# Finer-grained hand-off of the q/k split between ScalarE and VectorE, per-bank output waits in the TensorE projections, and a reordered VectorE step in a pre-norm graph attention kernel

A Trainium2 kernel in raw Bass, reviewed for correctness before it was run.

## The reference

~~~python
import numpy as np
import jax
import jax.numpy as jnp
def _softmax(x, axis=-1):
    return jax.nn.softmax(x, axis=axis)
def _gelu(x):
    return jax.nn.gelu(x, approximate=True)
def _silu(x):
    return jax.nn.silu(x)
def _sigmoid(x):
    return jax.nn.sigmoid(x)
def _layernorm(x, axis=-1, eps=1e-05):
    m = jnp.mean(x, axis=axis, keepdims=True)
    v = jnp.var(x, axis=axis, keepdims=True)
    return (x - m) / jnp.sqrt(v + eps)
def _scatter_add(tgt, idx, src, axis=0):
    return tgt.at[idx].add(src)
def _segment_sum(src, seg, n):
    return jax.ops.segment_sum(src, seg, n)
kernel_name = 'mk_adj_preln_d1_adj_r2_c2107b'
def setup_inputs(seed: int=0):
    np.random.seed(seed)
    _w = jnp.asarray
    def _rec_inputs():
        import jax
        import jax.numpy as jnp
        _gk = jax.random.key(seed)
        x = -0.0001538 + 1 * jax.random.normal(jax.random.fold_in(_gk, 1), (128, 128, 384), jnp.float32)
        _a = jax.random.bernoulli(jax.random.fold_in(_gk, 2), 0.03125, (128, 128, 128))
        _a = jnp.logical_or(_a, jnp.eye(128, dtype=bool))
        adj = _a
        return (x, adj)
    x, adj = _rec_inputs()
    def _L0_gnn_setup():
        import jax, jax.numpy as jnp
        import numpy as np
        B, S, H = (4, 1024, 384)
        NUM_HEADS = 6
        HEAD_SIZE = H // NUM_HEADS
        NEG = -9000000000000000.0
        def _heads(x):
            b, s, _ = x.shape
            return x.reshape(b, s, NUM_HEADS, HEAD_SIZE).transpose(0, 2, 1, 3)
        key = jax.random.key(seed)
        ks = jax.random.split(key, 10)
        seq_inputs = jax.random.normal(ks[0], (B, S, H), dtype=jnp.float32)
        gm = jax.random.randint(ks[1], (B, S, S), 0, 2) > 0
        graph_mask = gm | jnp.eye(S, dtype=bool)[None]
        sc = 1.0 / np.sqrt(H)
        Wq = jax.random.normal(ks[2], (H, H), dtype=jnp.float32) * sc
        bq = jnp.zeros((H,), dtype=jnp.float32)
        Wk = jax.random.normal(ks[3], (H, H), dtype=jnp.float32) * sc
        bk = jnp.zeros((H,), dtype=jnp.float32)
        Wv = jax.random.normal(ks[4], (H, H), dtype=jnp.float32) * sc
        bv = jnp.zeros((H,), dtype=jnp.float32)
        Wf = jax.random.normal(ks[5], (H, H), dtype=jnp.float32) * sc
        bf = jnp.zeros((H,), dtype=jnp.float32)
        return {'seq_inputs': seq_inputs, 'Wq': Wq, 'bq': bq, 'Wk': Wk, 'bk': bk, 'Wv': Wv, 'bv': bv, 'Wf': Wf, 'bf': bf, 'graph_mask': graph_mask}
    _L0_gnn_all = _L0_gnn_setup()
    _L0_gnn_in = {k: v for k, v in _L0_gnn_all.items() if k in ('Wq', 'bq', 'Wk', 'bk', 'Wv', 'bv', 'Wf', 'bf')}
    del _L0_gnn_all
    return {'x': x, 'adj': adj, 'L0_gnn_Wq': _L0_gnn_in['Wq'], 'L0_gnn_bq': _L0_gnn_in['bq'], 'L0_gnn_Wk': _L0_gnn_in['Wk'], 'L0_gnn_bk': _L0_gnn_in['bk'], 'L0_gnn_Wv': _L0_gnn_in['Wv'], 'L0_gnn_bv': _L0_gnn_in['bv'], 'L0_gnn_Wf': _L0_gnn_in['Wf'], 'L0_gnn_bf': _L0_gnn_in['bf']}
def reference(x, adj, L0_gnn_Wq, L0_gnn_bq, L0_gnn_Wk, L0_gnn_bk, L0_gnn_Wv, L0_gnn_bv, L0_gnn_Wf, L0_gnn_bf):
    import jax
    import jax.numpy as jnp
    def _L0_gnn_ref(seq_inputs, Wq, bq, Wk, bk, Wv, bv, Wf, bf, graph_mask):
        import jax, jax.numpy as jnp
        import numpy as np
        B, S, H = (4, 1024, 384)
        NUM_HEADS = 6
        HEAD_SIZE = H // NUM_HEADS
        NEG = -9000000000000000.0
        def _heads(x):
            b, s, _ = x.shape
            return x.reshape(b, s, NUM_HEADS, HEAD_SIZE).transpose(0, 2, 1, 3)
        q = _heads(seq_inputs @ Wq + bq)
        k = _heads(seq_inputs @ Wk + bk)
        v = _heads(seq_inputs @ Wv + bv)
        scores = jnp.einsum('bhqd,bhkd->bhqk', q, k) / np.sqrt(HEAD_SIZE)
        bias = jnp.where(graph_mask, 0.0, NEG)[:, None]
        probs = jax.nn.softmax(scores + bias, axis=-1)
        ctx = jnp.einsum('bhqk,bhkd->bhqd', probs, v)
        ctx = ctx.transpose(0, 2, 1, 3).reshape(seq_inputs.shape[0], seq_inputs.shape[1], H)
        return ctx @ Wf + bf
    h = jnp.maximum(_layernorm(x, axis=-1), 0.0)
    x = x + _L0_gnn_ref(h, L0_gnn_Wq, L0_gnn_bq, L0_gnn_Wk, L0_gnn_bk, L0_gnn_Wv, L0_gnn_bv, L0_gnn_Wf, L0_gnn_bf, adj)
    return x
_drawn_inputs = setup_inputs
def setup_inputs(seed=0):
    import zlib
    import numpy as np
    out = dict(_drawn_inputs(seed))
    spreads = {'L0_gnn_bq': (0.0, 0.67),
     'L0_gnn_bk': (0.0, 0.8),
     'L0_gnn_bv': (0.0, 0.1),
     'L0_gnn_bf': (0.0, 0.1)}
    factors = {}
    for name, (base, spread) in spreads.items():
        noise = np.random.default_rng([zlib.crc32(name.encode()), seed]).standard_normal(out[name].shape)
        drawn = base * np.exp(spread * noise) if base else spread * noise
        out[name] = jnp.asarray(drawn.astype(out[name].dtype))
    for name, factor in factors.items():
        out[name] = (out[name] * factor).astype(out[name].dtype)
    return out
~~~

## The kernel before

This version passed the check below.

~~~python
from contextlib import ExitStack
import concourse.bass as bass
from concourse import mybir
F32 = mybir.dt.float32
F32R = mybir.dt.float32r
U8 = mybir.dt.uint8
ALU = mybir.AluOpType
ACT = mybir.ActivationFunctionType
P = 128
RING = 8
GROUP = 4
LEAD_M = 11
LEAD_N = 9
LEAD_H = 8
LEAD_V = 1
LEAD_X = 4
NORM_EPS = 1e-5
MASKED = 9000000000000000.0
def bass_preln_graph_attention(nc, x, adj, Wq, bq, Wk, bk, Wv, bv, Wf, bf, out):
    B, S, H = x.shape
    C = H // P
    D = 64
    NH = H // D
    HALF = NH // 2
    ROOT = 0.125
    O_RING = 4
    V_RING = 4
    N_RING = 4
    TILES = 2 * C
    SHARE = [[0], [1, 2], [3, 4], [5]]
    TILE = [(0, 0), (0, 1), (1, 0), (0, 2), (1, 1), (1, 2)]
    assert S == P and H == C * P and C == 3 and D * NH == H and B % RING == 0
    START, FIRST = -LEAD_M, GROUP
    LOOPS = (B - LEAD_M - FIRST) // RING
    SPLIT_AT = (START + 4, START + 7, START + 8, START + 9)
    AFTER, END = FIRST + RING * LOOPS, B + 1
    with ExitStack() as ctx:
        def sb(name, shape, dt=F32):
            return ctx.enter_context(nc.sbuf_tensor(name, shape, dt))
        def psum(name, shape):
            return ctx.enter_context(nc.psum_tensor(name, shape, F32))
        def sem(name):
            return ctx.enter_context(nc.semaphore(name))
        w_hi = sb("w_hi", [P, 4, C, H], F32R)
        w_lo = sb("w_lo", [P, 4, C, H], F32R)
        bias_qk = sb("bias_qk", [P, TILES])
        bv_rows = sb("bv_rows", [P, H])
        bf_rows = sb("bf_rows", [P, H])
        ident = sb("ident", [P, P])
        minus_half = sb("minus_half", [P, 1])
        table_probe = sb("table_probe", [P, 1])
        x_in = sb("x_in", [P, RING, H])
        x_bf = sb("x_bf", [P, RING, H])
        h_rows = sb("h_rows", [P, 2, H])
        hT_hi = sb("hT_hi", [P, C, RING, P], F32R)
        hT_lo = sb("hT_lo", [P, C, RING, P], F32R)
        HI, LO = range(2)
        q_parts = sb("q_parts", [P, 2, C, 2, GROUP * P], F32R)
        k_parts = sb("k_parts", [P, 2, 2, C, GROUP, 2, P], F32R)
        adj_in = sb("adj_in", [P, 2, GROUP, P], U8)
        mask = sb("mask", [P, 2, P])
        neg_max = sb("neg_max", [P, NH])
        row_sum = sb("row_sum", [P, NH])
        inv_sum = sb("inv_sum", [P, NH])
        pieces = (V_RING * H, NH * P, NH * P, NH * P, 2 * NH * P)
        shared = sb("shared", [P, sum(pieces)])
        w_raw = shared[:, 0:4 * C * H].rearrange("p (w c n) -> p w c n", w=4, c=C)
        views = [shared[:, sum(pieces[:i]):sum(pieces[:i + 1])] for i in range(5)]
        v_rows = views[0].rearrange("p (r n) -> p r n", r=V_RING)
        neg_scores, probs, probs_n = [v.rearrange("p (h n) -> p h n", h=NH) for v in views[1:4]]
        pT = views[4].rearrange("p (r h n) -> p r h n", r=2, h=NH)
        cT_hi = sb("cT_hi", [P, 2, C, P], F32R)
        cT_lo = sb("cT_lo", [P, 2, C, P], F32R)
        out_rows = sb("out_rows", [P, O_RING, H])
        bn = sb("bn", [P, N_RING, 6])
        mean_var = sb("mean_var", [P, N_RING, 2])
        var_eps = sb("var_eps", [P, N_RING, 1])
        rstd = sb("rstd", [P, N_RING, 1])
        shift = sb("shift", [P, N_RING, 1])
        ps_sc = [psum(f"ps_sc{i}", [P, 512]) for i in range(2)]
        ps_pT = psum("ps_pT", [P, 2, 512])
        ps_ctx = psum("ps_ctx", [P, 512])
        ps_hT = psum("ps_hT", [P, 512])
        ps_v = psum("ps_v", [P, 512])
        ps_qk = psum("ps_qk", [P, 512])
        w_loaded = [sem(f"w_loaded{i}") for i in range(4)]
        b_loaded = sem("b_loaded")
        x_loaded = [sem(f"x_loaded{i}") for i in range(RING)]
        adj_loaded = [sem(f"adj_loaded{i}") for i in range(2)]
        out_stored = [sem(f"out_stored{i}") for i in range(O_RING)]
        zeroed = sem("zeroed")
        consts_ready = sem("consts_ready")
        w_hi_ready = sem("w_hi_ready")
        w_lo_ready = sem("w_lo_ready")
        bn_done = sem("bn_done")
        moments = sem("moments")
        var_ready = sem("var_ready")
        rstd_done = sem("rstd_done")
        norm_ready = sem("norm_ready")
        h_ready = sem("h_ready")
        hT_ready = sem("hT_ready")
        hT_hi_ready = sem("hT_hi_ready")
        hT_split = sem("hT_split")
        qk_ready = sem("qk_ready")
        qk_hi_ready = sem("qk_hi_ready")
        qk_drained = sem("qk_drained")
        k_zeroed = sem("k_zeroed")
        v_ready = sem("v_ready")
        v_drained = sem("v_drained")
        x_bf_ready = sem("x_bf_ready")
        mask_ready = sem("mask_ready")
        scores_ready = sem("scores_ready")
        masked = sem("masked")
        exp_done = sem("exp_done")
        inv_ready = sem("inv_ready")
        probs_ready = sem("probs_ready")
        pT_ready = sem("pT_ready")
        pT_drained = sem("pT_drained")
        ctx_ready = sem("ctx_ready")
        cT_hi_ready = sem("cT_hi_ready")
        cT_split = sem("cT_split")
        proj_ready = sem("proj_ready")
        out_ready = sem("out_ready")
        pool_passed, dve_passed = sem("pool_passed"), sem("dve_passed")
        adj_rows = adj
        W_Q, W_K, W_V, W_F = range(4)
        w_dram = [w.rearrange("(c p) n -> p c n", p=P) for w in (Wq, Wk, Wv, Wf)]
        def count(it, s, per=1, plus=0):
            return it * (RING * per) + (s * per + plus)
        def lap(it, s, ring=RING):
            return it * (RING // ring) + (s // ring + 1)
        def wait(eng, semaphore, value):
            if not isinstance(value, int) or value > 0:
                eng.wait_ge(semaphore, value)
        def held(eng, value):
            return value if isinstance(value, int) else eng.snap(value)
        def inside(it, s):
            return not isinstance(it, int) or 0 <= s < B
        def run(eng, step):
            for s in range(START, FIRST):
                step(0, s)
            with eng.Fori(0, LOOPS) as it:
                for s in range(FIRST, FIRST + RING):
                    step(it, s)
            for s in range(AFTER, END):
                step(0, s)
        def group_tiles(it, s):
            g = s // GROUP + 1
            if isinstance(it, int) and not 0 <= g < B // GROUP:
                return []
            return [(t, it * (2 * TILES) + (g * TILES + t)) for t in SHARE[s % GROUP]]
        def hT_bank(it, s):
            return ps_ctx if isinstance(it, int) and s < LEAD_H and s % 2 else ps_hT
        def second_bank(it, s):
            return ps_sc[1] if isinstance(it, int) and s < 0 else ps_v
        def k_rows(e):
            return slice(e * D, e * D + D)
        def k_zeros(group, e):
            return k_parts[k_rows(e), group % 2, :, :, :, 1 - e, :].rearrange("p a c j n -> p (a c j) n")
        def zero_k(eng, group, e):
            to = k_zeros(group, e)
            eng.tensor_scalar(to, ident[k_rows(e), None, :].broadcast_to([D, to.shape[1], P]), 0.0, None,
                              ALU.mult).then_inc(k_zeroed, 1)
        def tile_parts(it, s, t, part):
            kind, c = TILE[t]
            par = (s // GROUP + 1) % 2
            if kind == 0:
                return [(slice(0, P), q_parts[:, part, c, par, :].rearrange("p (j n) -> p j n", j=GROUP))]
            return [(k_rows(e), k_parts[k_rows(e), par, part, c, :, e, :]) for e in range(2)]
        def head_scores(h):
            return ps_sc[h // 4][:, h % 4 * P:h % 4 * P + P]
        def out_bank(s):
            return (ps_v, ps_qk)[len(SHARE[s % GROUP]) - 1]
        def tiles_before(it, s, place):
            s -= 1
            while len(SHARE[s % GROUP]) <= place:
                s -= 1
            made = s // GROUP * TILES + TILES + SHARE[s % GROUP][place] + 1
            if isinstance(it, int):
                return min(made, B // GROUP * TILES)
            return it * (2 * TILES) + made
        block = ctx.enter_context(nc.Block())
        @block.sync
        def _(sp):
            LEAD = 13
            LEAD_ADJ = 2 * GROUP
            def at(it, s):
                return held(sp, count(it, s))
            def load_x(it, s):
                if inside(it, s):
                    here = at(it, s)
                    wait(sp, x_bf_ready, count(it, s, plus=1 - RING))
                    wait(sp, h_ready, count(it, s, plus=1 - RING))
                    sp.dma_start(x_in[:, s % RING, :], x[bass.ds(here, 1), :, :].rearrange("b p n -> (b p) n")).then_inc(x_loaded[s % RING], 16)
            def load_adj(it, s):
                if inside(it, s) and s % GROUP == 0:
                    here, made = at(it, s), held(sp, count(it, s, plus=-GROUP))
                    if not isinstance(it, int):
                        sp.wait_ge(adj_loaded[s // GROUP % 2], 16)
                    wait(sp, mask_ready, made)
                    sp.dma_start(adj_in[:, s // GROUP % 2, :, :], adj_rows[:, bass.ds(here, GROUP), :]).then_inc(adj_loaded[s // GROUP % 2], 16)
            def load_w(i):
                sp.dma_start(w_raw[:, i, :, :], w_dram[i]).then_inc(w_loaded[i], 16)
            def store(it, s):
                here = at(it, s)
                wait(sp, out_ready, count(it, s, plus=1))
                sp.dma_start(out[bass.ds(here, 1), :, :].rearrange("b p n -> (b p) n"), out_rows[:, s % O_RING, :]).then_inc(out_stored[s % O_RING], 16)
            for s in range(GROUP):
                load_x(0, s)
            load_w(W_Q)
            load_x(0, GROUP)
            load_x(0, GROUP + 1)
            load_w(W_K)
            with nc.allow_non_contiguous_dma("biases, a column for each chunk of features"):
                sp.dma_start(bias_qk[:, 0:C], bq.rearrange("(c p) -> p c", p=P)).then_inc(b_loaded, 16)
                sp.dma_start(bias_qk[:, C:TILES], bk.rearrange("(c p) -> p c", p=P)).then_inc(b_loaded, 16)
            load_w(W_V)
            sp.dma_start(bv_rows[:], bv.rearrange("(a n) -> a n", a=1).broadcast_to([P, H])).then_inc(b_loaded, 16)
            sp.dma_start(bf_rows[:], bf.rearrange("(a n) -> a n", a=1).broadcast_to([P, H])).then_inc(b_loaded, 16)
            for s in range(GROUP + 2, RING):
                load_x(0, s)
            load_w(W_F)
            for s in range(LEAD_ADJ):
                load_adj(0, s)
            for s in range(RING, LEAD):
                load_x(0, s)
            loops = (B - LEAD) // RING
            with sp.Fori(0, loops) as it:
                for s in range(RING):
                    store(it, s)
                    load_x(it, s + LEAD)
                    load_adj(it, s + LEAD_ADJ)
            for s in range(RING * loops, B):
                store(0, s)
                load_x(0, s + LEAD)
                load_adj(0, s + LEAD_ADJ)
            for i in range(O_RING):
                sp.wait_ge(out_stored[i], 16 * (B // O_RING))
        @block.gpsimd
        def _(pool):
            pool.memset(ident[:], 0.0).then_inc(zeroed, 1)
            pool.memset(minus_half[:], -0.5).then_inc(consts_ready, 1)
            pool.wait_ge(zeroed, 1)
            pool.affine_select(out=ident[:], in_=ident[:], compare_op=ALU.not_equal, fill=1.0, base=0,
                               pattern=[[-1, P]], channel_multiplier=1).then_inc(consts_ready, 1)
            pool.wait_ge(consts_ready, 2)
            def norm_factors(it, s):
                if not inside(it, s):
                    return
                r = s % N_RING
                wait(pool, h_ready, count(it, s, plus=1 - N_RING))
                wait(pool, var_ready, count(it, s, plus=1))
                pool.tensor_tensor(rstd[:, r, :], var_eps[:, r, :], minus_half[:], ALU.pow).then_inc(rstd_done, 1)
                wait(pool, rstd_done, count(it, s, plus=1))
                pool.sem_inc(pool_passed)
                pool.tensor_scalar(shift[:, r, :], mean_var[:, r, 0:1], rstd[:, r, :], -1.0, ALU.mult, ALU.mult).then_inc(norm_ready, 1)
            def make_mask(it, s):
                if not inside(it, s):
                    return
                wait(pool, masked, count(it, s - 2, NH, NH))
                wait(pool, adj_loaded[s // GROUP % 2], lap(it, s) * 16)
                pool.sem_inc(pool_passed)
                pool.tensor_scalar(mask[:, s % 2, :], adj_in[:, s // GROUP % 2, s % GROUP, :], -1.0,
                                   MASKED / ROOT, ALU.add, ALU.mult).then_inc(mask_ready, 1)
            def add_bf(it, s):
                if not inside(it, s):
                    return
                if isinstance(it, int) and s == 0:
                    pool.wait_ge(b_loaded, 64)
                wait(pool, out_ready, count(it, s, plus=1 - RING))
                wait(pool, x_loaded[s % RING], lap(it, s) * 16)
                pool.tensor_tensor(x_bf[:, s % RING, :], x_in[:, s % RING, :], bf_rows[:], ALU.add).then_inc(x_bf_ready, 1)
            def normalise(it, s):
                if not inside(it, s):
                    return
                wait(pool, pT_ready, count(it, s))
                wait(pool, inv_ready, count(it, s, plus=1))
                pool.sem_inc(pool_passed)
                for h in range(NH):
                    last = pool.tensor_scalar(probs_n[:, h, :], probs[:, h, :], inv_sum[:, h:h + 1], 1.0,
                                              ALU.mult, ALU.mult)
                last.then_inc(probs_ready, 1)
            def step(it, s):
                make_mask(it, s + 1)
                add_bf(it, s + LEAD_X)
                normalise(it, s)
                norm_factors(it, s + LEAD_M)
                if isinstance(it, int) and s == SPLIT_AT[-1]:
                    for e in range(2):
                        zero_k(pool, 1, e)
                        pool.wait_ge(k_zeroed, 3 + e)
            run(pool, step)
        @block.scalar
        def _(act):
            act.wait_ge(consts_ready, 2)
            act.activation(table_probe[:], minus_half[:], ACT.Exp)
            to = k_zeros(0, 1)
            act.activation(to, ident[k_rows(1), None, :].broadcast_to([D, to.shape[1], P]), ACT.Copy, scale=0.0).then_inc(k_zeroed, 1)
            def layer_norm(it, s):
                if not inside(it, s):
                    return
                wait(act, hT_ready, count(it, s, plus=-1))
                wait(act, x_loaded[s % RING], lap(it, s) * 16)
                wait(act, norm_ready, count(it, s, plus=1))
                act.activation(h_rows[:, s % 2, :], x_in[:, s % RING, :], ACT.Relu,
                               bias=shift[:, s % N_RING, :], scale=rstd[:, s % N_RING, :]).then_inc(h_ready, 1)
            def exps(it, s):
                if not inside(it, s):
                    return
                wait(act, probs_ready, count(it, s))
                for h in range(NH):
                    wait(act, masked, count(it, s, NH, h + 1))
                    last = act.activation(probs[:, h, :], neg_scores[:, h, :], ACT.Exp,
                                          bias=neg_max[:, h:h + 1], scale=-1.0, accum_out=row_sum[:, h:h + 1])
                last.then_inc(exp_done, 1)
            def hT_to_hi(it, s):
                if not inside(it, s):
                    return
                wait(act, hT_ready, count(it, s, plus=1))
                act.activation(hT_hi[:, :, s % RING, :], hT_bank(it, s)[:, 0:H].rearrange("p (c n) -> p c n", c=C),
                               ACT.Copy).then_inc(hT_hi_ready, 1)
            def drain_qk(it, s):
                for place, (t, number) in enumerate(group_tiles(it, s)):
                    if isinstance(it, int) and number == 0:
                        act.wait_ge(b_loaded, 64)
                    wait(act, qk_ready, number + 1)
                    kind, c = TILE[t]
                    for rows, to in tile_parts(it, s, t, HI):
                        last = act.activation(to, (ps_qk, second_bank(it, s))[place][rows, :].rearrange("p (j n) -> p j n", j=GROUP),
                                              ACT.Identity, bias=bias_qk[rows, kind * C + c:kind * C + c + 1])
                    last.then_inc(qk_hi_ready, 1)
            def drain_pT(it, s):
                if not inside(it, s):
                    return
                wait(act, pT_ready, count(it, s, plus=1))
                act.activation(pT[:, s % 2, :, :].rearrange("p (b h) n -> p b (h n)", b=2), ps_pT[:, :, 0:HALF * P],
                               ACT.Copy).then_inc(pT_drained, 1)
            def step(it, s):
                exps(it, s)
                layer_norm(it, s + LEAD_N)
                drain_qk(it, s)
                hT_to_hi(it, s + LEAD_H)
                drain_pT(it, s)
                if isinstance(it, int) and s in SPLIT_AT:
                    i = SPLIT_AT.index(s)
                    act.wait_ge(w_loaded[i], 16)
                    act.activation(w_hi[:, i, :, :], w_raw[:, i, :, :], ACT.Copy).then_inc(w_hi_ready, 1)
            run(act, step)
        @block.tensor
        def _(pe):
            pe.wait_ge(consts_ready, 2)
            def three_passes(o, hi, lo, w_hi_part, w_lo_part, stationary_w=False):
                n = 0
                for c in range(C):
                    for a, w in ((hi, w_hi_part), (hi, w_lo_part), (lo, w_hi_part)):
                        lhsT, rhs = (w(c), a(c)) if stationary_w else (a(c), w(c))
                        last = pe.matmul(o, lhsT, rhs, start=(n == 0), stop=(n == 3 * C - 1))
                        n += 1
                return last
            def scores(it, s):
                if not inside(it, s):
                    return
                g = s // GROUP
                if s % GROUP == 0:
                    if isinstance(it, int) and g < 2:
                        pe.wait_ge(k_zeroed, 2 * g + 2)
                    wait(pe, qk_drained, it * (2 * TILES) + (g + 1) * TILES)
                wait(pe, masked, count(it, s, NH))
                j = (s % GROUP) * P
                for c in range(C):
                    o = ps_sc[c // 2][:, c % 2 * 2 * P:(c % 2 + 1) * 2 * P]
                    for n, (a, b) in enumerate(((HI, HI), (HI, LO), (LO, HI))):
                        last = pe.matmul(o, q_parts[:, a, c, g % 2, j:j + P], k_parts[:, g % 2, b, c, s % GROUP, :, :],
                                         start=(n == 0), stop=(n == 2))
                last.then_inc(scores_ready, 1)
            def context(it, s):
                if not inside(it, s):
                    return
                wait(pe, v_drained, count(it, s, plus=1))
                wait(pe, cT_split, count(it, s))
                wait(pe, pT_drained, count(it, s, plus=1))
                for h in range(NH):
                    o = D * (h % 2)
                    last = pe.matmul(ps_ctx[o:o + D, (h // 2) * P:(h // 2 + 1) * P],
                                     v_rows[:, s % V_RING, h * D:(h + 1) * D], pT[:, s % 2, h, :],
                                     start=True, stop=True)
                last.then_inc(ctx_ready, 1)
            def transpose_h(it, s):
                if not inside(it, s):
                    return
                wait(pe, hT_split, count(it, s - (isinstance(it, int) and s < LEAD_H)))
                wait(pe, h_ready, count(it, s, plus=1))
                for c in range(C):
                    last = pe.transpose(hT_bank(it, s)[:, c * P:(c + 1) * P], h_rows[:, s % 2, c * P:(c + 1) * P], ident[:])
                last.then_inc(hT_ready, 1)
            def project_v(it, s):
                if not inside(it, s):
                    return
                step_s = s - LEAD_V
                if isinstance(it, int) and s == 0:
                    pe.wait_ge(w_lo_ready, W_V + 1)
                wait(pe, v_drained, count(it, s))
                wait(pe, out_ready, count(it, step_s - 1))
                if not isinstance(it, int) or step_s > 1:
                    wait(pe, qk_drained, tiles_before(it, step_s, 1))
                wait(pe, hT_split, count(it, s, plus=1))
                r = s % RING
                three_passes(ps_v[:, 0:H], lambda c: hT_hi[:, c, r, :], lambda c: hT_lo[:, c, r, :],
                             lambda c: w_hi[:, W_V, c, :], lambda c: w_lo[:, W_V, c, :]).then_inc(v_ready, 1)
            def project_qk(it, s):
                g = s // GROUP + 1
                slots = slice(g % 2 * GROUP, g % 2 * GROUP + GROUP)
                for place, (t, number) in enumerate(group_tiles(it, s)):
                    if t == 0:
                        wait(pe, hT_split, count(it, g * GROUP, plus=GROUP))
                    if place and second_bank(it, s) is ps_v:
                        wait(pe, v_drained, count(it, s + LEAD_V, plus=1))
                    elif place:
                        wait(pe, qk_drained, tiles_before(it, s, 1))
                    else:
                        wait(pe, qk_drained, tiles_before(it, s, 0))
                    i, m = (W_Q, W_K)[TILE[t][0]], TILE[t][1]
                    if isinstance(it, int) and g == 0:
                        pe.wait_ge(w_lo_ready, i + 1)
                    cols = slice(m * P, (m + 1) * P)
                    three_passes((ps_qk, second_bank(it, s))[place][:, :],
                                 lambda c: hT_hi[:, c, slots, :], lambda c: hT_lo[:, c, slots, :],
                                 lambda c: w_hi[:, i, c, cols], lambda c: w_lo[:, i, c, cols],
                                 stationary_w=True).then_inc(qk_ready, 1)
            def project_out(it, s):
                if not inside(it, s):
                    return
                if isinstance(it, int) and s == 0:
                    pe.wait_ge(w_lo_ready, W_F + 1)
                tiles = group_tiles(it, s + 1)
                if len(tiles) == 2:
                    wait(pe, qk_drained, tiles[0][1] + 1)
                elif inside(it, s + 1 + LEAD_V):
                    wait(pe, v_drained, count(it, s + 1 + LEAD_V, plus=1))
                wait(pe, out_ready, count(it, s))
                wait(pe, cT_split, count(it, s, plus=1))
                r = s % 2
                three_passes(out_bank(s + 1)[:, 0:H], lambda c: cT_hi[:, r, c, :], lambda c: cT_lo[:, r, c, :],
                             lambda c: w_hi[:, W_F, c, :], lambda c: w_lo[:, W_F, c, :]).then_inc(proj_ready, 1)
            def transpose_probs(it, s):
                if not inside(it, s):
                    return
                wait(pe, pT_drained, count(it, s))
                wait(pe, probs_ready, count(it, s, plus=1))
                for h in range(NH):
                    c = (h % HALF) * P
                    last = pe.transpose(ps_pT[:, h // HALF, c:c + P], probs_n[:, h, :], ident[:])
                last.then_inc(pT_ready, 1)
            def step(it, s):
                project_v(it, s + LEAD_V)
                context(it, s - 1)
                project_qk(it, s)
                filled = len(group_tiles(it, s)) > 0
                if not filled:
                    scores(it, s + 1)
                transpose_h(it, s + LEAD_H)
                project_out(it, s - 1)
                transpose_probs(it, s)
                if filled:
                    scores(it, s + 1)
            run(pe, step)
        @block.vector
        def _(dve):
            dve.wait_ge(consts_ready, 2)
            zero_k(dve, 0, 0)
            def row_moments(it, s):
                if not inside(it, s):
                    return
                r = s % N_RING
                wait(dve, norm_ready, count(it, s, plus=1 - N_RING))
                wait(dve, x_loaded[s % RING], lap(it, s) * 16)
                dve.bn_stats(bn[:, r, :], x_in[:, s % RING, :]).then_inc(bn_done, 1)
                wait(dve, bn_done, count(it, s, plus=1))
                dve.sem_inc(dve_passed)
                dve.bn_aggr(mean_var[:, r, :], bn[:, r, :]).then_inc(moments, 1)
                wait(dve, moments, count(it, s, plus=1))
                dve.tensor_scalar(var_eps[:, r, :], mean_var[:, r, 1:2], NORM_EPS, None, ALU.add).then_inc(var_ready, 1)
            def mask_and_max(it, s):
                if not inside(it, s):
                    return
                wait(dve, mask_ready, count(it, s, plus=1))
                wait(dve, scores_ready, count(it, s, plus=1))
                dve.sem_inc(dve_passed)
                for h in range(NH):
                    dve.tensor_tensor_reduce(neg_scores[:, h, :], head_scores(h),
                                             mask[:, s % 2, :], -ROOT, 3.0e38, ALU.add, ALU.min,
                                             neg_max[:, h:h + 1]).then_inc(masked, 1)
            def split_context(it, s):
                if not inside(it, s):
                    return
                r = s % 2
                wait(dve, ctx_ready, count(it, s, plus=1))
                dve.tensor_copy(cT_hi[:, r, :, :].rearrange("p c n -> p (c n)"), ps_ctx[:, 0:H]).then_inc(cT_hi_ready, 1)
                wait(dve, cT_hi_ready, count(it, s, plus=1))
                dve.tensor_tensor(cT_lo[:, r, :, :].rearrange("p c n -> p (c n)"), ps_ctx[:, 0:H],
                                  cT_hi[:, r, :, :].bitcast(F32).rearrange("p c n -> p (c n)"),
                                  ALU.subtract).then_inc(cT_split, 1)
            def invert_sums(it, s):
                if not inside(it, s):
                    return
                wait(dve, exp_done, count(it, s, plus=1))
                dve.reciprocal(inv_sum[:], row_sum[:]).then_inc(inv_ready, 1)
            def hT_to_lo(it, s):
                if not inside(it, s):
                    return
                wait(dve, hT_hi_ready, count(it, s, plus=1))
                dve.tensor_tensor(hT_lo[:, :, s % RING, :], hT_bank(it, s)[:, 0:H].rearrange("p (c n) -> p c n", c=C),
                                  hT_hi[:, :, s % RING, :].bitcast(F32), ALU.subtract).then_inc(hT_split, 1)
            def qk_to_lo(it, s):
                for place, (t, number) in enumerate(group_tiles(it, s)):
                    wait(dve, qk_hi_ready, number + 1)
                    kind, c = TILE[t]
                    for (rows, to), (_, hi) in zip(tile_parts(it, s, t, LO), tile_parts(it, s, t, HI)):
                        last = dve.scalar_tensor_tensor(to, (ps_qk, second_bank(it, s))[place][rows, :].rearrange("p (j n) -> p j n", j=GROUP),
                                                        bias_qk[rows, kind * C + c:kind * C + c + 1], hi.bitcast(F32),
                                                        ALU.add, ALU.subtract)
                    last.then_inc(qk_drained, 1)
            def drain_v(it, s):
                if not inside(it, s):
                    return
                if isinstance(it, int) and s == 0:
                    dve.wait_ge(b_loaded, 64)
                wait(dve, v_ready, count(it, s, plus=1))
                dve.tensor_tensor(v_rows[:, s % V_RING, :], ps_v[:, 0:H], bv_rows[:], ALU.add).then_inc(v_drained, 1)
            def residual(it, s):
                if not inside(it, s):
                    return
                wait(dve, x_bf_ready, count(it, s, plus=1))
                wait(dve, out_stored[s % O_RING], (lap(it, s, O_RING) - 1) * 16)
                wait(dve, proj_ready, count(it, s, plus=1))
                dve.tensor_tensor(out_rows[:, s % O_RING, :], out_bank(s + 1)[:, 0:H], x_bf[:, s % RING, :],
                                  ALU.add).then_inc(out_ready, 1)
            def step(it, s):
                drain_v(it, s + LEAD_V)
                split_context(it, s - 1)
                invert_sums(it, s)
                qk_to_lo(it, s)
                hT_to_lo(it, s + LEAD_H)
                row_moments(it, s + LEAD_M)
                residual(it, s - 1)
                mask_and_max(it, s + 1)
                if isinstance(it, int) and s in SPLIT_AT:
                    i = SPLIT_AT.index(s)
                    dve.wait_ge(w_hi_ready, i + 1)
                    dve.tensor_tensor(w_lo[:, i, :, :], w_raw[:, i, :, :], w_hi[:, i, :, :].bitcast(F32),
                                      ALU.subtract).then_inc(w_lo_ready, 1)
            run(dve, step)
_INS = ["x", "adj", "L0_gnn_Wq", "L0_gnn_bq", "L0_gnn_Wk", "L0_gnn_bk", "L0_gnn_Wv", "L0_gnn_bv", "L0_gnn_Wf", "L0_gnn_bf"]
def kernel(**inputs):
    import numpy as _np
    import concourse.bacc as _bacc
    from concourse import mybir as _mybir
    from concourse.bass_utils import run_bass_kernel_spmd as _run
    nc = _bacc.Bacc("TRN2", target_bir_lowering=False, num_devices=1)
    arrays, args = {}, []
    for name in _INS:
        a = _np.asarray(inputs[name])
        if name == "adj":
            a = a.transpose(1, 0, 2)
        a = _np.ascontiguousarray(a)
        arrays[f"in_{name}_dram"] = a
        args.append(nc.dram_tensor(f"in_{name}_dram", a.shape, _mybir.dt.from_np(a.dtype), kind="ExternalInput").ap())
    shape = inputs["x"].shape
    args.append(nc.dram_tensor("out_0_dram", shape, _mybir.dt.from_np(_np.dtype("float32")), kind="ExternalOutput").ap())
    bass_preln_graph_attention(nc, *args)
    r = _run(nc, [arrays], core_ids=[0])
    return r.results[0]["out_0_dram"]
~~~

## The change

The change shortens the waits between engines in the software pipeline. ScalarE signals `qk_hi_ready` after each half of a k tile, so VectorE can start on the low part of the first half while ScalarE rounds the second. TensorE waits for the residual add only as far as the PSUM bank it is about to write requires: `project_v` may wait one row less, and `project_qk` gains its own wait for `ps_qk`. VectorE runs `residual` and `mask_and_max` earlier in its step, so that output and softmax work is released sooner.

~~~diff
--- before.py
+++ after.py
@@ -28,8 +28,9 @@
     N_RING = 4
     TILES = 2 * C
     SHARE = [[0], [1, 2], [3, 4], [5]]
     TILE = [(0, 0), (0, 1), (1, 0), (0, 2), (1, 1), (1, 2)]
+    HI_STEPS = sum(1 + kind for kind, _ in TILE)
     assert S == P and H == C * P and C == 3 and D * NH == H and B % RING == 0
     START, FIRST = -LEAD_M, GROUP
     LOOPS = (B - LEAD_M - FIRST) // RING
     SPLIT_AT = (START + 4, START + 7, START + 8, START + 9)
@@ -166,8 +167,10 @@
             par = (s // GROUP + 1) % 2
             if kind == 0:
                 return [(slice(0, P), q_parts[:, part, c, par, :].rearrange("p (j n) -> p j n", j=GROUP))]
             return [(k_rows(e), k_parts[k_rows(e), par, part, c, :, e, :]) for e in range(2)]
+        def hi_count(it, s, t, n):
+            return it * (2 * HI_STEPS) + ((s // GROUP + 1) * HI_STEPS + sum(1 + kind for kind, _ in TILE[:t]) + n)
         def head_scores(h):
             return ps_sc[h // 4][:, h % 4 * P:h % 4 * P + P]
         def out_bank(s):
             return (ps_v, ps_qk)[len(SHARE[s % GROUP]) - 1]
@@ -325,11 +328,10 @@
                         act.wait_ge(b_loaded, 64)
                     wait(act, qk_ready, number + 1)
                     kind, c = TILE[t]
                     for rows, to in tile_parts(it, s, t, HI):
-                        last = act.activation(to, (ps_qk, second_bank(it, s))[place][rows, :].rearrange("p (j n) -> p j n", j=GROUP),
-                                              ACT.Identity, bias=bias_qk[rows, kind * C + c:kind * C + c + 1])
-                    last.then_inc(qk_hi_ready, 1)
+                        act.activation(to, (ps_qk, second_bank(it, s))[place][rows, :].rearrange("p (j n) -> p j n", j=GROUP),
+                                       ACT.Identity, bias=bias_qk[rows, kind * C + c:kind * C + c + 1]).then_inc(qk_hi_ready, 1)
             def drain_pT(it, s):
                 if not inside(it, s):
                     return
                 wait(act, pT_ready, count(it, s, plus=1))
@@ -399,9 +401,12 @@
                 step_s = s - LEAD_V
                 if isinstance(it, int) and s == 0:
                     pe.wait_ge(w_lo_ready, W_V + 1)
                 wait(pe, v_drained, count(it, s))
-                wait(pe, out_ready, count(it, step_s - 1))
+                if out_bank(step_s) is ps_v:
+                    wait(pe, out_ready, count(it, step_s - 1))
+                else:
+                    wait(pe, out_ready, count(it, step_s - 2))
                 if not isinstance(it, int) or step_s > 1:
                     wait(pe, qk_drained, tiles_before(it, step_s, 1))
                 wait(pe, hT_split, count(it, s, plus=1))
                 r = s % RING
@@ -418,8 +423,9 @@
                     elif place:
                         wait(pe, qk_drained, tiles_before(it, s, 1))
                     else:
                         wait(pe, qk_drained, tiles_before(it, s, 0))
+                        wait(pe, out_ready, count(it, s - 1))
                     i, m = (W_Q, W_K)[TILE[t][0]], TILE[t][1]
                     if isinstance(it, int) and g == 0:
                         pe.wait_ge(w_lo_ready, i + 1)
                     cols = slice(m * P, (m + 1) * P)
@@ -512,11 +518,11 @@
                 dve.tensor_tensor(hT_lo[:, :, s % RING, :], hT_bank(it, s)[:, 0:H].rearrange("p (c n) -> p c n", c=C),
                                   hT_hi[:, :, s % RING, :].bitcast(F32), ALU.subtract).then_inc(hT_split, 1)
             def qk_to_lo(it, s):
                 for place, (t, number) in enumerate(group_tiles(it, s)):
-                    wait(dve, qk_hi_ready, number + 1)
                     kind, c = TILE[t]
-                    for (rows, to), (_, hi) in zip(tile_parts(it, s, t, LO), tile_parts(it, s, t, HI)):
+                    for n, ((rows, to), (_, hi)) in enumerate(zip(tile_parts(it, s, t, LO), tile_parts(it, s, t, HI))):
+                        wait(dve, qk_hi_ready, hi_count(it, s, t, n + 1))
                         last = dve.scalar_tensor_tensor(to, (ps_qk, second_bank(it, s))[place][rows, :].rearrange("p (j n) -> p j n", j=GROUP),
                                                         bias_qk[rows, kind * C + c:kind * C + c + 1], hi.bitcast(F32),
                                                         ALU.add, ALU.subtract)
                     last.then_inc(qk_drained, 1)
@@ -539,12 +545,12 @@
                 drain_v(it, s + LEAD_V)
                 split_context(it, s - 1)
                 invert_sums(it, s)
                 qk_to_lo(it, s)
+                residual(it, s - 1)
                 hT_to_lo(it, s + LEAD_H)
+                mask_and_max(it, s + 1)
                 row_moments(it, s + LEAD_M)
-                residual(it, s - 1)
-                mask_and_max(it, s + 1)
                 if isinstance(it, int) and s in SPLIT_AT:
                     i = SPLIT_AT.index(s)
                     dve.wait_ge(w_hi_ready, i + 1)
                     dve.tensor_tensor(w_lo[:, i, :, :], w_raw[:, i, :, :], w_hi[:, i, :, :].bitcast(F32),
~~~

## The check

The check is the build for the chip, then a run in the instruction-level simulator with its race detector on. The run must end, and the outputs must be finite and agree with the reference within bounds. The ways it can end:

A. it passes
B. a data race: two accesses to the same memory (SBUF, PSUM or DRAM) that nothing orders, a PSUM bank conflict among them
C. a semaphore race: a wait that different increments can meet, or an increment or clear that is not ordered with a wait and can change what the wait sees
D. deadlock or hang: instructions wait on each other for ever, whether the build finds the cycle, the simulator stops, or the run times out
E. NaN or inf turns up in an output or on the way
F. wrong values: finite, but they differ from the reference by more than the check allows
G. a read of memory that was never written or still holds another tile's data, or an access out of bounds
H. the build refuses the kernel: no space, an operand or instruction that the hardware rules do not allow, or a check of the builder such as low-precision accumulation
I. the chip stops the program with an error

## The review, before the run

**PSUM bank `ps_v` (least trusted).** Three things write it: `project_v`, the second q/k tile of a step, and `project_out` when `out_bank` picks it. At step t, `project_out(t-1)` writes `out_bank(t)` and `residual(t-1)` reads it. That bank is `ps_v` for t%4 = 0 or 3, and `ps_qk` for t%4 = 1 or 2.

`project_v(t+1)` is the first TensorE work of step t. The last output written before it is therefore `project_out(t-2)`, in `out_bank(t-1)`. The new test asks about `out_bank(step_s)`, the bank of an output not yet made. By case:
- t%4 = 0: waits for t-1; the previous output was in `ps_v`. Safe.
- t%4 = 1: waits for t-2; the previous output (t-1, %4 = 0) was in `ps_v`, so t-1 is needed. One short.
- t%4 = 2: waits for t-2; the previous output was in `ps_qk` and the one before in `ps_v`. Enough.
- t%4 = 3: waits for t-1; more than needed.

With numbers, at it=0, s=5: `project_out(3)` writes `ps_v[:, 0:H]` in step 4. `residual(3)` reads it and raises `out_ready` to 4. `project_v(6)` waits only for `out_ready` ≥ 3, which covers rows 0 to 2. At t=1 there is no earlier output, so 5 is the first bad step; it recurs every fourth step, epilogue included.

Other orderings that might cover it:
- `v_drained` ≥ 6 means `drain_v(5)`, the first op of VectorE step 4, ahead of `residual(3)`.
- `tiles_before(it, 5, 1)` walks back to step 2.
- `hT_split` ≥ 7 is several steps old.
- `scores(5)`, earlier on TensorE, needs `masked` ≥ 30. That is row 4, done in VectorE step 3.
- `transpose_probs(4)` needs `probs_ready` ≥ 5, which leads back through `inv_ready` to `invert_sums(4)`. That op precedes `qk_to_lo(4)` and `residual(3)` in VectorE step 4.
- The new `out_ready` wait in `project_qk`, and the one in `project_out`, come after `project_v` in the step.

Nothing orders VectorE's read of `ps_v` before TensorE's overwrite. The transposes and scores in between probably give VectorE time, so values may come out right. The accesses are still unordered, and they share a bank and all quadrants.

**Bank `ps_qk`.** Place 0 now waits `count(it, s - 1)`, covering `residual(s-2)`. `project_out` still waits for the place 0 tile through `qk_drained`. Safe.

**`qk_hi_ready` counts.** The kinds 0,0,1,0,1,1 give `HI_STEPS` = 9 per group and 18 per trip. `hi_count` adds a prefix of 0,1,2,4,5,7 plus n, matching ScalarE's order. Only ScalarE increments. The final value is 288. Safe.

**Split halves.** VectorE may read partitions 0–63 of a bank while ScalarE reads 64–127. The Trainium skill's PSUM page says different quadrants of one bank do not collide. The hi halves are disjoint too. A detector working by whole bank would object, which is a smaller doubt.

**Reordered VectorE step.** `residual(s-1)` needs `project_out(s-1)`. The `transpose_h(s+8)` before it needs only `hT_to_lo` up to row s+7, from the previous step. `mask_and_max(s+1)` needs Pool's `make_mask`, ahead of `norm_factors` in Pool's step. `row_moments(s+11)` feeds `norm_factors`, Pool's last call in the normal step. No cycle.

**Prologue and epilogue.** Non-positive integer waits are skipped. Groups outside 0–31 give no tiles. The `w_raw` alias is first overwritten at step -1, after the last split at step -2. Safe.

**Build and numerics.** Shapes, dtypes and operations are unchanged. The extra register-valued waits follow the pattern already used for `masked`.

Chances: A 8%, B 83%, C 1%, D 2%, E 1%, F 3%, G 1%, H 1%, I 0%.

Forecast: B

## The result

The version failed with a data race.

~~~text
PsumBankConflict: PSUM bank conflict (core 0): PE WRITE(ps_v) and the earlier DVE READ(ps_v) both use PSUM bank 6, partitions 0-31, and nothing orders them: the earlier instruction is DVE instruction #164 and engine PE is only synchronized with DVE instructions through #162. Two engines may not access one 2048-byte PSUM bank within the same 32-partition quadrant at the same time, reads included and whether or not their bytes overlap (here partitions 0-127 on DVE and 0-127 on PE): the bank is one single-ported RAM per partition and the hardware does not arbitrate. On trn2 the NEFF runs to completion and NRT reports TRAINIUM_NC_ERROR_TYPE_PSUM_COLLISION (NRT_EXEC_COMPLETED_WITH_ERR, code 1004), a colliding read can return corrupted data and a colliding Activation or DVE write is mostly dropped; measured for every pairing of a PE write, an Activation read or write and a DVE read or write in one block, clean across quadrants and across banks. Order the two with a semaphore wait, or put them on different banks. (neuron-cc's scheduler fences such pairs, in a pass concourse does not run; Tile serializes the accesses to each PSUM bank.)
Prior Instruction I-3840 : DVE TensorTensor wait:S[proj_ready]>=R[DVE_tmp_3817] out=[dt.float32@out_rows_set+1152:[[1536, 128], [1, 384]]] in=[dt.float32@ps_v_set:[[512, 128], [1, 384]], dt.float32@x_bf_set+1152:[[3072, 128], [1, 384]]] op=AluOpType.add  update:S[out_ready]++1
Current Instruction I-2184 :  PE Matmult wait:S[hT_split]>=R[PE_tmp_2181] out=[dt.float32@ps_v_set:[[512, 128], [1, 384]]] in=[dt.float32r@w_hi_set+2304:[[4608, 128], [1, 384]], dt.float32r@hT_hi_set+768:[[3072, 128], [1, 128]]] start_tensor_calc=True stop_tensor_calc=False tile_size=(128, 128) tile_position=(0, 0) 
~~~

## The repair

A later version passed the same check. Against the failing version:

~~~diff
--- before.py
+++ after.py
@@ -402,7 +402,7 @@
                 if isinstance(it, int) and s == 0:
                     pe.wait_ge(w_lo_ready, W_V + 1)
                 wait(pe, v_drained, count(it, s))
-                if out_bank(step_s) is ps_v:
+                if out_bank(step_s - 1) is ps_v:
                     wait(pe, out_ready, count(it, step_s - 1))
                 else:
                     wait(pe, out_ready, count(it, step_s - 2))
~~~

## Why

**The fault.** The failing version made the `out_ready` wait of `project_v` depend on a bank, but it tested the wrong output's bank:

`if out_bank(step_s) is ps_v:`

In step t, TensorE runs `project_v(t+1)` first and `project_out(t-1)` later. So the newest output issued before `project_v(t+1)` is row t-2, from step t-1. `project_out(it, s)` writes `out_bank(s + 1)`, so row t-2 lies in `out_bank(t-1)`. The failing line asks about `out_bank(t)`, where the next output will go.

`SHARE` has lengths 1, 2, 2, 1. `out_bank` is therefore `ps_v` for arguments 0 and 3 mod 4, and `ps_qk` for 1 and 2. The two questions differ at t%4 = 1 and t%4 = 3. At 3 the code waits for more rows than it needs. At 1 it takes the `else` branch and waits for `count(it, step_s - 2)`, one row too few.

**The message.**
- The DVE instruction reads `ps_v` and uses `out_rows_set+1152` and `x_bf_set+1152`. Since 1152 = 3 × 384, it is a `residual` on a row in slot 3.
- The PE instruction uses `w_hi_set+2304`, which is 2 × 3 × 384, so the weight is `W_V`. It also uses `hT_hi_set+768`, which is 6 × 128, so the ring slot is 6. It is the first matmul of `project_v` for a row that is 6 mod 8.
- Both waits hold registers, so both belong to the `Fori` body. There slot 3 is `residual` in step s = 4, and slot 6 is `project_v` in step s = 5.

Taking it = 0 as the example, `project_v(6)` waits for `out_ready` ≥ 3, met by rows 0 to 2, while `residual(3)` raises it to 4.

The latest VectorE work that TensorE has observed by then comes through `transpose_probs(4)`: `probs_ready`, then `inv_ready`, then `invert_sums(4)`. VectorE's code then runs the single `qk_to_lo` operation of that step, then `residual(3)`. This fits "only synchronized with DVE instructions through #162" and a residual at #164.

**The repair.** The one changed line tests `out_bank(step_s - 1)`, the bank that row t-2 used.
- At t%4 = 0 and 1 that is `ps_v`, and the wait covers row t-2.
- At t%4 = 2 and 3 it is `ps_qk`, and the shorter wait covers rows through t-3. The latest output in `ps_v` is then row t-3 or row t-4.

This is a cure: TensorE waits for the increment carried by the reading instruction itself.

**Unrelated lines.** `hi_count`, `HI_STEPS`, the per-half `qk_hi_ready` increments and the moved VectorE calls stay in the passing version. So does the new `out_ready` wait in `project_qk`; it guards `ps_qk`, which the shorter wait in `project_v` no longer covers. Moving `residual` earlier in its step puts it ahead of the `hT_split` increment of that step, as it already was of the `masked` increments, but TensorE waits for those only after this `project_v`, so the move does not close the gap.

**Not settled.** The message does not print the trip, nor what its instruction numbers count. No run shows whether values would have been wrong.

## On a chip

Yes, if the two accesses overlap in time: the Trainium skill's PSUM page says a TensorE write and a VectorE read in the same bank and quadrant raise `PSUM_COLLISION`, after which the run ends with status 1004 and the read mostly returns wrong data. The code also lets the matmul overwrite output rows that have not yet been read. Whether the work between the two would in practice keep them apart on silicon is shown by nothing here.

## The review in hindsight

The review was right in letter, bank, instructions and ring slots. The deciding step was to ask which output was last written before `project_v`, and then to tabulate the four values of t%4 against the bank tested: "t%4 = 1: waits for t-2; the previous output (t-1, %4 = 0) was in `ps_v`, so t-1 is needed. One short."

It then took s = 5 and searched the other semaphores for an order that might cover the gap. It found that TensorE's knowledge of VectorE ends at `invert_sums(4)`, ahead of `residual(3)`. The tool's pair is the one it named: a slot 3 residual against the value projection for ring slot 6.

Its smaller doubt, that a detector working by whole bank would object to the split halves, did not come true. The passing version keeps that hand-off. The remark that the work in between probably gives VectorE time remains untested.

## What to carry to other kernels

When an unconditional wait is narrowed to "only if the buffer is shared", check that the condition names the buffer of the access that came before, and not of one still to come. In a pipeline with rotating banks, write out one full period: for each step, the last user of the bank and the count that proves it finished. Then look for any other chain of semaphores that reaches past that user. Guard PSUM by bank and quadrant, as the Trainium skill's PSUM page advises, because reads collide as well as writes.
